# A change to a kernel

A Trainium2 kernel in raw Bass. Each change is traced through the code before it is run; then its result is given, and at the end why.

## The inputs

From the reference program:

~~~python
kernel_name = 'mk_sandwich_d2_jaxref_r8_d471f6'
~~~

The reference program's inputs, by name, type and shape:

~~~text
L0_attn_x: float32 [2, 1024, 128]
L0_attn_Wq: float32 [128, 128]
L0_attn_Wk: float32 [128, 128]
L0_attn_Wv: float32 [128, 128]
L0_attn_Wproj: float32 [128, 128]
L0_attn_bproj: float32 [128]
L0_attn_Wpre: float32 [128, 128]
L0_attn_bpre: float32 [128]
L0_attn_pi: float32 [1]
L0_ffn_router_weight: float32 [8, 128]
L0_ffn_ff_pre_act_weight: float32 [8, 512, 128]
L0_ffn_gate_weight: float32 [8, 512, 128]
L0_ffn_ff_post_act_weight: float32 [8, 128, 512]
L1_attn_Wq: float32 [128, 128]
L1_attn_Wk: float32 [32, 128]
L1_attn_Wv: float32 [32, 128]
L1_attn_Wo: float32 [128, 128]
L1_attn_E: float32 [255, 8]
L1_ffn_fc1_A: float32 [32, 128, 64]
L1_ffn_fc1_B: float32 [32, 64, 512]
L1_ffn_fc2_A: float32 [32, 512, 64]
L1_ffn_fc2_B: float32 [32, 64, 128]
L1_ffn_fc1_logits: float32 [32]
L1_ffn_fc2_logits: float32 [32]
~~~

## The kernel

This version passes the check below. Parts that the changes do not touch are left out, as marked.

~~~python
from contextlib import ExitStack, contextmanager
import concourse.bass as bass
from concourse import mybir
from concourse.alu_op_type import AluOpType as ALU
P = 128
B, N, C = 2, 1024, 128
TOK = B * N
NT = TOK // P
QT_N = N // P
H, DH = 16, 8
SPLIT = 3
KR = SPLIT * SPLIT * DH
E, DFF, TOPK = 8, 512, 2
CAP = -(-5 * TOK * TOPK // (4 * E))
FT = DFF // P
# ... lines 16 to 20 left out
SLOTS = CAP // P
HALF = CAP // 2
XC = C + E + 1
# ... lines 24 to 72 left out
def project(nc, tag, b, xn, wq, wk, wv, QT, KT, V, idf, qd, kd, s_near, s_rest, scale, pre, logits, later=None):
# ... lines 74 to 78 left out
    with phase(nc, tag) as ph:
# ... lines 80 to 92 left out
        with nc.Block() as block:
# ... lines 94 to 117 left out
            def _(act):
# ... lines 119 to 122 left out
                for c in range(2):
                    act.wait_ge(s_q, c + 1)
                    a(qparts[0][:, half(c)], psQ[:, c, :], ACT.Copy, scale=scale).then_inc(s_qhi, 1)
# ... lines 126 to 135 left out
                for t in range(QT_N):
                    act.wait_ge(s_l, 2 * t + 1)
                    a(L[:, t, 0:HN], psT[:, 0, :], ACT.Copy, scale=negpi[:, 0:1]).then_inc(s_even, 1)
            @block.vector
            def _(dve):
                v = nc.vector
                for c in range(2):
                    dve.wait_ge(s_qhi, c + 1)
                    v.scalar_tensor_tensor(out=rq[:, c, :], in0=psQ[:, c, :], scalar=scale, in1=qparts[0][:, half(c)],
# ... lines 145 to 186 left out
def attend_quads(nc, tag, b, QT, KT, V, L, attn, con, s_near, s_rest, fill=None):
    QUADS, J, GRP = H // 4, 4, 4
# ... lines 189 to 191 left out
    with phase(nc, tag) as ph:
# ... lines 193 to 201 left out
        psO = ph.pb("psO", [P, GRP * P])
# ... lines 203 to 205 left out
        with nc.Block() as block:
# ... lines 207 to 213 left out
            def _(pe):
# ... lines 215 to 222 left out
                def values(hq, qt, first):
# ... lines 224 to 229 left out
                    for kt in range(QT_N):
                        for j in range(J):
                            last = nc.tensor.matmul(psO[32 * j:32 * j + 32, (qt % GRP) * P:(qt % GRP + 1) * P], Vh[:, kt, j, :],
# ... lines 233 to 277 left out
            def _(dve):
# ... lines 279 to 286 left out
                def quad(hq, first=False):
                    for i in range(NTILE):
# ... lines 289 to 292 left out
                        nc.vector.tensor_tensor_reduce(out=Z[:, j, :], in0=psS[:, j % 2, :], in1=L[:, qt, :], scale=1.0, scalar=3e38,
# ... lines 294 to 321 left out
            def _(act):
                def copy_out(hq, o, first=False):
# ... lines 324 to 326 left out
                    nc.scalar.activation(Os[:], psO[:], ACT.Copy).then_inc(s_os, 1)
# ... lines 328 to 344 left out
def project_pair(nc, tag, xn, wq, wk, wv, QT, KT, V, idf, qd, kd, parts, s_near, scale, far):
# ... lines 346 to 348 left out
    with phase(nc, tag) as ph:
# ... lines 350 to 359 left out
        with nc.Block() as block:
# ... lines 361 to 392 left out
            def _(act):
# ... lines 394 to 399 left out
                for b in range(B):
                    for c in range(2):
                        n = 2 * b + c + 1
                        act.wait_ge(s_q, n)
                        a(qp[b][:, 0, half(c)], psQ[:, c, :], ACT.Copy, scale=scale).then_inc(s_qhi, 1)
# ... lines 405 to 414 left out
            def _(dve):
                v = nc.vector
                for b in range(B):
                    for c in range(2):
                        n = 2 * b + c + 1
                        dve.wait_ge(s_qhi, n)
                        v.scalar_tensor_tensor(out=rq[:, c, :], in0=psQ[:, c, :], scalar=scale, in1=qp[b][:, 0, half(c)],
# ... lines 422 to 450 left out
def attend_direct(nc, tag, QT, KT, V, attn, con, spare, EBT, scratch, qd, kd, parts, s_one, s_near, s_rest, s_last, s_parts):
    PB, J, GRP = (H // 4) * QT_N, 4, 4
# ... lines 453 to 477 left out
    with phase(nc, tag) as ph:
# ... lines 479 to 496 left out
        psO = ph.pb("psO", [P, GRP * P])
# ... lines 498 to 503 left out
        with nc.Block() as block:
            @block.tensor
            def _(pe):
# ... lines 507 to 566 left out
                def values(G, i):
# ... lines 568 to 574 left out
                    for j in range(J):
                        last = nc.tensor.matmul(psO[32 * j:32 * j + 32, (qt % GRP) * P:(qt % GRP + 1) * P], Vh[:, b, order(qt)[i], hq, :],
# ... lines 577 to 615 left out
            def _(dve):
                v = nc.vector
                def tile(G, j):
# ... lines 619 to 625 left out
                    v.tensor_tensor_reduce(out=Zb[:, G % ZR, j, 0:width], in0=psS[:, u % 2, 0:width], in1=A[:, u % AR, 0:width], scale=1.0,
# ... lines 627 to 638 left out
                def copy_out(c):
# ... lines 640 to 642 left out
                    v.tensor_copy(Os[:], psO[:]).then_inc(s_os, 1)
# ... lines 644 to 715 left out
                            gather(G * J + i // 2 + AHEAD)
            @block.sync
            def _(sp):
                def store(u):
                    sp.wait_ge(s_rows, u + 1)
                    if u >= QT_N:
                        sp.wait_ge(s_bias[u % AR], 16 * (u // AR))
                    sp.dma_start(scratch[u % QT_N][:, 0:REL], rows[u % RW]).then_inc(s_wr[u % RW], 16)
                def fetch(u):
                    qt = (u // J) % QT_N
                    sp.wait_ge(s_wr[u % RW], 16 * (u // RW + 1))
                    if u >= AR:
                        sp.wait_ge(s_h, u - AR + 1)
                    src = scratch[u % QT_N]
                    skew = bass.AP(src.tensor, src.offset + 255 - P * (qt - lo(qt) // P), [[BAND - 1, P], [1, hi(qt) - lo(qt)]])
                    sp.dma_start(A[:, u % AR, 0:hi(qt) - lo(qt)], skew).then_inc(s_bias[u % AR], 16)
                def part(n):
                    i, kr = n // 2, 2 * GKV * DH
                    if n % 2 == 0:
                        sp.dma_start(qd[1][i].rearrange("(d h) n -> h d n", d=DH), parts[0][:, i, :]).then_inc(s_parts, 16)
                    else:
                        sp.dma_start(kd[1][i, 0:kr, :].rearrange("(d v) n -> v d n", d=DH), parts[1][0:kr, i, :]).then_inc(s_parts, 16)
                for G in range(-4, GROUPS):
                    for j in range(J):
                        u = G * J + j + AHEAD
                        if j % 2 == 0 and 0 <= G < 3:
                            part(2 * G + j // 2)
                        if j % 2 and -3 <= G < 3:
                            n = 2 * (G + 3) + j // 2
                            if n < SPLIT:
                                query_rows(sp, QT[:, 0], qd[0], n, slice(J, 2 * J)).then_inc(s_rest, 16)
                            else:
                                n -= SPLIT
                                key_rows(sp, KT[:, 0], kd[0], n // SPLIT, n % SPLIT, slice(2, 2 * GKV), 2 * GKV).then_inc(s_rest, 16)
                        if j % 2 and 3 <= G < 6:
                            n = 2 * (G - 3) + j // 2
                            query_rows(sp, QT[:, 0], qd[0], n % SPLIT, slice((2 + n // SPLIT) * J, (3 + n // SPLIT) * J)).then_inc(s_last, 16)
                        if j == 3 and 6 <= G < 6 + NQ:
                            n = G - 6
                            if n == 0:
                                sp.wait_ge(s_parts, 16 * 2 * SPLIT)
                            query_rows(sp, QT[:, 1], qd[1], n // 4, slice(n % 4 * J, (n % 4 + 1) * J)).then_inc(s_load, 16)
                        if j == 3 and 6 + NQ <= G < 6 + NQ + NK:
                            n = G - 6 - NQ
                            key_rows(sp, KT[:, 1], kd[1], n // SPLIT, n % SPLIT, slice(0, 2 * GKV), 2 * GKV).then_inc(s_load, 16)
                        if 0 <= u < TILES:
                            store(u)
                        if 0 <= u - 2 < TILES:
                            fetch(u - 2)
                for i in range(AR):
                    sp.wait_ge(s_bias[i], 16 * (TILES // AR))
def sparse_experts(nc, tag, logits, xr, y, con, wp, wg, wo, W1, W2, primitives, logit_rows, logit_all, xin, ydr, s_init, s_y):
    full = [P, NT, E]
    flat = "p t e -> p (t e)"
    with phase(nc, tag) as ph:
        p, w, sel, key = (ph.sb(n, full) for n in "p w sel key".split())
        cand, pick = ph.sb("cand", full), ph.sb("pick", [P, TOPK, NT, E])
        r, r2 = ph.sb("r", [P, NT]), ph.sb("r2", [P, NT])
        wide = ph.sb("wide", [P, NT, E, HI])
        col, junk = ph.sb("col", [P, TOK]), ph.sb("junk", [P, TOK])
        ok, thr, cnt, hot, lo, unit, step, tmp = (ph.sb(n, [P, 1]) for n in "ok thr cnt hot lo unit step tmp".split())
        thrw, thrt = ph.sb("thrw", [P, P]), ph.sb("thrt", [P, E])
        gt, eq = ph.sb("gt", full), ph.sb("eq", full)
        gtb, eqb, keptb = ph.sb("gtb", full, BF16), ph.sb("eqb", full, BF16), ph.sb("keptb", full, BF16)
        tot, run = ph.sb("tot", [P, E, NT]), ph.sb("run", [P, E, NT])
        left = ph.sb("left", [P, E])
        rank = ph.sb("rank", full)
        idx = ph.sb("idx", [P, TOPK, NT], U32)
        lr, la = ph.sb("lr", [P, 2, KT_C]), ph.sb("la", [P, 2, 32])
        mx, sm = ph.sb("mx", [P, 2]), ph.sb("sm", [P, 2])
        (A1, s_a1), (B1, s_b1), (A2, s_a2), (B2, s_b2) = (
            (ph.sb(n, [P, KT_C, cols]), ph.sem(n)) for n, cols in (("A1", C), ("B1", DFF), ("A2", DFF), ("B2", C)))
        WP, WG = ph.sb("WP", [P, 2, DFF]), ph.sb("WG", [P, 2, DFF])
        WO = ph.sb("WO", [P, 2, FT, C])
        xe = ph.sb("xe", [P, 3, SLOTS, XC])
        he = ph.sb("he", [P, 2, CAP])
        sg = ph.sb("sg", [P, 2, HALF])
        ye = ph.sb("ye", [P, 2, FT, CAP])
        oe = ph.sb("oe", [P, 2, SLOTS, C])
        psA = ph.pb("psA", [P, 1024])
# ... lines 796 to 801 stand in the diff
        ps1, ps2 = psO[:, 0:512], psO[:, 512:1024]
        (s_own, s_exp, s_arg, s_wide, s_col, s_ok, s_n, s_thr, s_cmp, s_pre, s_kept, s_place) = (
            ph.sem(n) for n in "own exp arg wide col ok n thr cmp pre kept place".split())
        s_l, s_larg, s_lexp, s_sc, s_mm, s_w12 = (ph.sem(n) for n in "l larg lexp sc mm w12".split())
        s_idx, s_out = (ph.sem(n) for n in "idx out".split())
        s_w = [ph.sem("w0"), ph.sem("w1")]
        s_xe = [ph.sem(f"xe{i}") for i in range(3)]
        s_t, s_h, s_pg, s_sg, s_ye, s_o, s_oe, s_add = (ph.sem(n) for n in "t h pg sg ye o oe add".split())
        rev, jfac, onehot0, blk, sub, ones, sel16 = (con[n] for n in "rev jfac j blk below ones sel16".split())
        idf, dump, slot0, again = con["idf"], con["dump"], con["slot0"], con["again"]
        STAGES = 8
        ph.sems.append(s_init)
        kw = xr[:, :, C:C + E]
        units = [(f, half) for f in range(FT) for half in range(2)]
        NU = len(units)
        with nc.Block() as block:
            @block.sync
            def _(sp):
                def weights(e):
                    s = e % 2
                    sp.dma_start(WP[:, s, :], wp[e]).then_inc(s_w[s], 16)
                    sp.dma_start(WG[:, s, :], wg[e]).then_inc(s_w[s], 16)
                    sp.dma_start(WO[:, s], wo[e].rearrange("(f p) h -> p f h", p=P)).then_inc(s_w[s], 16)
                def rows(e):
                    sp.dma_start(xe[:, e % 3], xin[e * CAP:(e + 1) * CAP].rearrange("(p j) c -> p j c", j=SLOTS)).then_inc(s_xe[e % 3], 16)
                sp.dma_start(lr[:], logit_rows).then_inc(s_l, 16)
                sp.dma_start(la[:], logit_all).then_inc(s_l, 16)
                for dst, sem, src in ((A1, s_a1, primitives[0]), (B2, s_b2, primitives[3]), (B1, s_b1, primitives[1]), (A2, s_a2, primitives[2])):
                    sp.dma_start(dst[:], src.rearrange("(k p) n -> p k n", p=P)).then_inc(sem, 16)
                weights(0)
                weights(1)
                sp.wait_ge(s_out, TOPK * NT * 16)
                for e in range(3):
                    rows(e)
                for e in range(2, E):
                    sp.wait_ge(s_o, e - 1)
                    weights(e)
                    if e + 1 < E:
                        sp.wait_ge(s_add, SLOTS * 16 * (e - 1))
                        rows(e + 1)
                sp.wait_ge(s_add, SLOTS * 16 * E)
                for c in range(NCH):
                    sp.dma_start(y[:, c * TC:(c + 1) * TC, :], ydr[c * CH:(c + 1) * CH].rearrange("(t p) c -> p t c", p=P)).then_inc(s_y[c], 16)
            @block.vector
            def _(dve):
                v = nc.vector
                own = Chain(dve, s_own)
                ew = lambda a: spread(a[:].unsqueeze(2), full)
                own(v.reduce_max(r[:], logits[:], AX))
                v.tensor_tensor(p[:], logits[:], ew(r), ALU.subtract).then_inc(s_arg, 1)
                dve.wait_ge(s_exp, 1)
                own(v.reduce_sum(r[:], p[:], AX))
                own(v.reciprocal(r[:], r[:]))
                own(v.tensor_tensor(p[:], p[:], ew(r), ALU.mult))
                own(v.tensor_copy(cand[:], p[:]))
                for k in range(TOPK):
                    one = pick[:, k]
                    own(v.reduce_max(r[:], cand[:], AX))
                    own(v.tensor_tensor(one, cand[:], ew(r), ALU.is_equal))
                    own(v.tensor_tensor(one, one, spread(rev[:].unsqueeze(1), full), ALU.mult))
                    own(v.reduce_max(r[:], one, AX))
                    own(v.tensor_tensor(one, one, ew(r), ALU.is_equal))
                    own(v.scalar_tensor_tensor(out=cand[:], in0=one, scalar=-4.0, in1=cand[:], op0=ALU.mult, op1=ALU.add))
                own(v.tensor_tensor(sel[:], pick[:, 0], pick[:, 1], ALU.add))
                own(v.tensor_tensor(w[:], p[:], sel[:], ALU.mult))
                own(v.reduce_sum(r[:], w[:], AX))
                own(v.tensor_scalar(r[:], r[:], EPS_MOE, None, ALU.max))
                own(v.reciprocal(r[:], r[:]))
                own(v.tensor_tensor(w[:], w[:], ew(r), ALU.mult))
                own(v.tensor_scalar(cand[:], sel[:], -1.0, None, ALU.add))
                own(v.tensor_tensor(key[:], w[:], cand[:], ALU.add))
                v.tensor_copy(wide[:], spread(key[:].unsqueeze(3), [P, NT, E, HI])).then_inc(s_wide, 1)
                for c in range(4):
                    dve.wait_ge(s_col, c + 1)
                    own(v.tensor_copy(col[:, c * 512:(c + 1) * 512], wideT[c]))
                for st in range(STAGES):
                    if st == 0:
                        own(v.tensor_copy(thr[:], jfac[:, 0:1]))
                    elif st == 1:
                        own(v.tensor_tensor(thr[:], lo[:], jfac[:, 1:2], ALU.mult))
# ... lines 882 to 889 left out
                    v.tensor_scalar(ok[:], cnt[:], float(CAP), None, ALU.is_ge).then_inc(s_ok, 1)
                    dve.wait_ge(s_n, 2 * st + 1 if st < 2 else st + 3)
                    if st < 2:
                        own(v.tensor_scalar(hot[:], psN[:, 0:1], onehot0[:, 0:1], -1.0, ALU.subtract, ALU.add))
                        own(v.tensor_scalar(hot[:], hot[:], 0.0, None, ALU.is_equal))
                        v.tensor_tensor(hot[:], hot[:], thr[:], ALU.mult).then_inc(s_ok, 1)
                        dve.wait_ge(s_n, 2 * st + 2)
                        own(v.tensor_copy(lo[:], psN[:, 0:1]))
                    else:
                        own(v.tensor_scalar(tmp[:], psN[:, 0:1], -1.0, None, ALU.add))
                        own(v.scalar_tensor_tensor(out=lo[:], in0=tmp[:], scalar=step[:, 0:1], in1=lo[:], op0=ALU.mult, op1=ALU.add))
                v.tensor_copy(thrw[:], spread(lo[:], [P, P])).then_inc(s_thr, 1)
                dve.wait_ge(s_n, STAGES + 3)
                own(v.tensor_copy(thrt[:], psN[:, 0:E]))
                te = spread(thrt[:].unsqueeze(1), full)
                own(v.tensor_tensor(gt[:], key[:], te, ALU.is_gt))
                own(v.tensor_tensor(eq[:], key[:], te, ALU.is_equal))
                own(v.tensor_copy(gtb[:], gt[:]))
                v.tensor_copy(eqb[:], eq[:]).then_inc(s_cmp, 1)
                dve.wait_ge(s_pre, 1)
                own(v.tensor_copy(tot[:], psC.rearrange("p (t e) -> p e t", e=E)))
                own(v.reduce_sum(left[:], tot[:], AX))
                own(v.tensor_scalar(left[:], left[:], -1.0, float(CAP), ALU.mult, ALU.add))
                own(v.tensor_copy(tot[:], psR[:, 1, :].rearrange("p (t e) -> p e t", e=E)))
                own(v.tensor_tensor_scan(run[:].rearrange("p e t -> p (e t)"), again[:].rearrange("p e t -> p (e t)"),
                                         tot[:].rearrange("p e t -> p (e t)"), 0.0, ALU.mult, ALU.add))
                own(v.tensor_tensor(run[:], run[:], tot[:], ALU.subtract))
                own(v.tensor_tensor(rank[:], psR[:, 0, :].rearrange("p (t e) -> p t e", e=E), run[:].rearrange("p e t -> p t e"), ALU.add))
                own(v.tensor_tensor(rank[:], rank[:], spread(left[:].unsqueeze(1), full), ALU.is_lt))
                own(v.tensor_tensor(eq[:], eq[:], rank[:], ALU.mult))
                own(v.tensor_tensor(gt[:], gt[:], eq[:], ALU.add))
                own(v.tensor_tensor(gt[:], gt[:], sel[:], ALU.mult))
                v.tensor_copy(keptb[:], gt[:]).then_inc(s_kept, 1)
                own(v.tensor_tensor(w[:], w[:], gt[:], ALU.mult))
                own(v.reduce_sum(r2[:], w[:], AX))
                own(v.tensor_scalar(r2[:], r2[:], EPS_MOE, None, ALU.max))
                own(v.reciprocal(r2[:], r2[:]))
                own(v.tensor_tensor(kw, w[:], ew(r2), ALU.mult))
                dve.wait_ge(s_place, 1)
                own(v.tensor_copy(tot[:], psK[:, 1, :].rearrange("p (t e) -> p e t", e=E)))
                own(v.tensor_tensor_scan(run[:].rearrange("p e t -> p (e t)"), again[:].rearrange("p e t -> p (e t)"),
                                         tot[:].rearrange("p e t -> p (e t)"), 0.0, ALU.mult, ALU.add))
                own(v.tensor_tensor(run[:], run[:], tot[:], ALU.subtract))
                own(v.tensor_tensor(rank[:], psK[:, 0, :].rearrange("p (t e) -> p t e", e=E), run[:].rearrange("p e t -> p t e"), ALU.add))
                own(v.tensor_tensor(rank[:], rank[:], spread(slot0[:].unsqueeze(1), full), ALU.add))
                own(v.scalar_tensor_tensor(out=rank[:], in0=rank[:], scalar=dump[:, 0:1], in1=gt[:], op0=ALU.subtract, op1=ALU.mult))
                for k in range(TOPK):
                    own(v.tensor_tensor(cand[:], rank[:], pick[:, k], ALU.mult))
                    own(v.reduce_sum(r[:], cand[:], AX))
                    v.tensor_scalar(idx[:, k, :], r[:], dump[:, 0:1], None, ALU.add).then_inc(s_idx, 1)
                    dve.wait_ge(s_idx, k + 1)
                dve.wait_ge(s_l, 32)
                own(v.reduce_max(mx[:], la[:], AX))
                own(v.tensor_tensor(la[:], la[:], spread(mx[:].unsqueeze(2), [P, 2, 32]), ALU.subtract))
                v.tensor_tensor(lr[:], lr[:], spread(mx[:].unsqueeze(2), [P, 2, KT_C]), ALU.subtract).then_inc(s_larg, 1)
                dve.wait_ge(s_lexp, 2)
                own(v.reduce_sum(sm[:], la[:], AX))
                own(v.reciprocal(sm[:], sm[:]))
                own(v.tensor_tensor(lr[:], lr[:], spread(sm[:].unsqueeze(2), [P, 2, KT_C]), ALU.mult))
                dve.wait_ge(s_a1, 16)
                v.tensor_tensor(A1[:], A1[:], spread(lr[:, 0].unsqueeze(2), [P, KT_C, C]), ALU.mult).then_inc(s_sc, 1)
                dve.wait_ge(s_b2, 16)
                v.tensor_tensor(B2[:], B2[:], spread(lr[:, 1].unsqueeze(2), [P, KT_C, C]), ALU.mult).then_inc(s_sc, 1)
                dve.wait_ge(s_mm, 1)
                v.tensor_copy(W1[:], ps1).then_inc(s_w12, 1)
                dve.wait_ge(s_mm, 2)
                v.tensor_copy(junk[:, 0:DFF], ps2).then_inc(s_w12, 1)
                dve.wait_ge(s_mm, 3)
                v.tensor_copy(W2[:], ps1.rearrange("p (f c) -> p f c", c=C)).then_inc(s_w12, 1)
                def scale(e):
                    dve.wait_ge(s_o, e + 1)
                    if e >= 2:
                        dve.wait_ge(s_add, SLOTS * 16 * (e - 1))
                    v.tensor_tensor(oe[:, e % 2], psO[:, 0:CAP].rearrange("p (j c) -> p j c", c=C),
                                    spread(xe[:, e % 3, :, C + e:C + e + 1], [P, SLOTS, C]), ALU.mult).then_inc(s_oe, 1)
                for e in range(E):
                    for u, (f, half) in enumerate(units):
                        k = e * NU + u
                        dve.wait_ge(s_sg, k + 1)
                        if u == 0 and e >= 2:
# ... lines 970 to 978 stand in the diff
                nc.scalar.activation(p[:], p[:], ACT.Exp).then_inc(s_exp, 1)
                act.wait_ge(s_larg, 1)
                nc.scalar.activation(la[:], la[:], ACT.Exp).then_inc(s_lexp, 1)
                nc.scalar.activation(lr[:], lr[:], ACT.Exp).then_inc(s_lexp, 1)
                def turn(e):
                    act.wait_ge(s_t, e + 1)
                    if e >= 2:
                        act.wait_ge(s_pg, NU * (e - 1))
                    nc.scalar.activation(he[:, e % 2, :], psA[:, 0:CAP], ACT.Copy).then_inc(s_h, 1)
                turn(0)
                for e in range(E):
                    for u in range(NU):
                        k = e * NU + u
                        act.wait_ge(s_pg, k + 1)
                        if k >= 2:
                            act.wait_ge(s_ye, k - 1)
                        nc.scalar.activation(sg[:, k % 2, :], psG[:, k % 2, 0:HALF], ACT.Silu).then_inc(s_sg, 1)
                        if u == 4 and e + 1 < E:
                            turn(e + 1)
            @block.tensor
            def _(pe):
                pe.wait_ge(s_wide, 1)
                for c in range(4):
                    for t in range(4):
                        last = nc.tensor.transpose(wideT[c][:, t * P:(t + 1) * P], wide[:, c * 4 + t].rearrange("p e j -> p (e j)"), idf[:])
                    last.then_inc(s_col, 1)
                n = 0
                for st in range(STAGES):
                    n += 1
                    pe.wait_ge(s_ok, n)
                    nc.tensor.matmul(psN[:, 0:1], blk[:], ok[:], start=True, stop=True).then_inc(s_n, 1)
                    if st < 2:
                        n += 1
                        pe.wait_ge(s_ok, n)
                        nc.tensor.matmul(psN[:, 0:1], blk[:], hot[:], start=True, stop=True).then_inc(s_n, 1)
                pe.wait_ge(s_thr, 1)
                nc.tensor.matmul(psN[:, 0:E], thrw[:], sel16[:], start=True, stop=True).then_inc(s_n, 1)
                pe.wait_ge(s_cmp, 1)
                nc.tensor.matmul(psC, ones[:], gtb[:].rearrange(flat), start=True, stop=True)
                nc.tensor.matmul(psR[:, 0, :], sub[:], eqb[:].rearrange(flat), start=True, stop=True)
                nc.tensor.matmul(psR[:, 1, :], ones[:], eqb[:].rearrange(flat), start=True, stop=True).then_inc(s_pre, 1)
                pe.wait_ge(s_kept, 1)
                nc.tensor.matmul(psK[:, 0, :], sub[:], keptb[:].rearrange(flat), start=True, stop=True)
                nc.tensor.matmul(psK[:, 1, :], ones[:], keptb[:].rearrange(flat), start=True, stop=True).then_inc(s_place, 1)
                pe.wait_ge(s_sc, 1)
                pe.wait_ge(s_b1, 16)
                for k in range(KT_C):
                    last = nc.tensor.matmul(ps1, A1[:, k, :], B1[:, k, :], start=k == 0, stop=k == KT_C - 1)
                last.then_inc(s_mm, 1)
                pe.wait_ge(s_sc, 2)
                pe.wait_ge(s_a2, 16)
                for k in range(KT_C):
                    last = nc.tensor.matmul(ps2, B2[:, k, :], A2[:, k, :], start=k == 0, stop=k == KT_C - 1)
                last.then_inc(s_mm, 1)
                pe.wait_ge(s_w12, 2)
                for f in range(FT):
                    last = nc.tensor.transpose(ps1[:, f * C:(f + 1) * C], junk[:, f * P:(f + 1) * P], idf[:])
                last.then_inc(s_mm, 1)
                def turn(e):
                    pe.wait_ge(s_xe[e % 3], 16 * (e // 3 + 1))
                    if e:
                        pe.wait_ge(s_h, e)
                    for j in range(SLOTS):
                        last = nc.tensor.transpose(psA[:, j * P:(j + 1) * P], xe[:, e % 3, j, 0:C], idf[:])
                    last.then_inc(s_t, 1)
                def back(e):
                    pe.wait_ge(s_ye, NU * (e + 1))
                    if e:
                        pe.wait_ge(s_oe, e)
                    else:
# ... lines 1049 to 1057 stand in the diff
                    pe.wait_ge(s_w[e % 2], 48 * (e // 2 + 1))
                    for u, (f, half) in enumerate(units):
                        k = e * NU + u
                        if k >= 2:
                            pe.wait_ge(s_ye, k - 1)
# ... lines 1063 to 1069 stand in the diff
                back(E - 1)
            @block.gpsimd
            def _(pool):
                g = nc.gpsimd
                pool.wait_ge(s_init, 32)
                for k in range(TOPK):
                    pool.wait_ge(s_idx, k + 1)
                    for t in range(NT):
                        g.indirect_dma_start(out=xin[:], out_offset=bass.IndirectOffsetOnAxis(ap=idx[:, k, t:t + 1], axis=0),
                                             in_=xr[:, t, :], in_offset=None).then_inc(s_out, 16)
                for e in range(E):
                    pool.wait_ge(s_oe, e + 1)
# ... lines 1082 to 1091 stand in the diff
    own(last)
    for i in range(len(tiles)):
        last = nc.vector.bn_aggr(agg[:, i, :], stats[:, i, :])
    own(last)
    return nc.vector.tensor_scalar(sc[:, 0, :], agg[:, :, 1], EPS_LN, None, ALU.add)
def scales(nc, own, agg, sc):
    own(nc.vector.reciprocal(sc[:, 0, :], sc[:, 0, :]))
    return nc.vector.scalar_tensor_tensor(out=sc[:, 1, :], in0=agg[:, :, 0], scalar=-1.0, in1=sc[:, 0, :], op0=ALU.mult, op1=ALU.mult)
def centre(nc, own, w, mean):
    own(nc.vector.reduce_sum(mean[:], w[:], AX))
    own(nc.vector.tensor_scalar(mean[:], mean[:], 1.0 / C, None, ALU.mult))
    many = mean[:].unsqueeze(2) if len(w.shape) == 3 else mean[:]
    return nc.vector.tensor_tensor(w[:], w[:], spread(many, list(w.shape)), ALU.subtract)
def middle(nc, tag, attn, wo, bo, xn, X, xr, hT, rt, logits, idf):
    with phase(nc, tag) as ph:
        aT = ph.sb("aT", [P, 2, CH])
        stats, agg = ph.sb("stats", [P, 2, NCH, TC, 6]), ph.sb("agg", [P, 2, NCH, TC, 2])
        sc = ph.sb("sc", [P, 2, NCH, 2, TC])
        mean = ph.sb("mean", [P, 1])
        psT, psR, psL = ph.pb("psT", [P, 2, CH]), ph.pb("psR", [P, NCH, TC, C]), ph.pb("psL", [P, NT, E])
        (s_w, s_bo, s_xb, s_xc, s_t, s_aT, s_y, s_ax, s_sx, s_nx, s_xt, s_hT, s_l, s_own, s_ids) = (
            ph.sem(n) for n in "w bo xb xc t aT y ax sx nx xt hT l own ids".split())
        s_m, s_r = [ph.sem(f"m{k}") for k in range(2)], [ph.sem(f"r{k}") for k in range(2)]
        tiles = lambda c: slice(c * TC, (c + 1) * TC)
        with nc.Block() as block:
            @block.tensor
            def _(pe):
                def turn(c):
                    if c >= 2:
                        pe.wait_ge(s_aT, c - 1)
                    for t in range(TC):
                        last = nc.tensor.transpose(psT[:, c % 2, t * P:(t + 1) * P], attn[:, c * TC + t, :], idf[:])
                    last.then_inc(s_t, 1)
                def project_out(c):
                    pe.wait_ge(s_w, 1)
                    pe.wait_ge(s_aT, c + 1)
                    if c < 2:
                        pe.wait_ge(s_xb, c + 1)
                    else:
                        pe.wait_ge(s_xc, c - 1)
                    for t in range(TC):
                        nc.tensor.matmul(psR[:, c, t, :], aT[:, c % 2, t * P:(t + 1) * P], wo[:], start=True, stop=False)
                        last = nc.tensor.matmul(psR[:, c, t, :], idf[:], xn[:, c * TC + t, :], start=False, stop=True)
                    last.then_inc(s_y, 1)
                def columns(c):
                    pe.wait_ge(s_nx, c + 1)
                    if c < 2:
                        pe.wait_ge(s_aT, c + 3)
                    else:
                        pe.wait_ge(s_hT, c - 1)
                    for t in range(TC):
                        last = nc.tensor.transpose(psT[:, c % 2, t * P:(t + 1) * P], xr[:, c * TC + t, 0:C], idf[:])
                    last.then_inc(s_xt, 1)
                def route(c):
                    pe.wait_ge(s_hT, c + 1)
                    for t in range(c * TC, (c + 1) * TC):
                        last = nc.tensor.matmul(psL[:, t, :], hT[:, t * P:(t + 1) * P], rt[:], start=True, stop=True)
                    last.then_inc(s_l, 1)
                turn(0)
                turn(1)
                project_out(0)
                turn(2)
                project_out(1)
                turn(3)
                project_out(2)
                project_out(3)
                for c in range(NCH):
                    if c:
                        route(c - 1)
                    columns(c)
                route(NCH - 1)
            @block.scalar
            def _(act):
                a = nc.scalar.activation
                def evict(c):
                    act.wait_ge(s_t, c + 1)
                    if c >= 2:
                        act.wait_ge(s_y, c - 1)
                    a(aT[:, c % 2, :], psT[:, c % 2, :], ACT.Copy).then_inc(s_aT, 1)
                def root(c, k):
                    act.wait_ge(s_m[k], c + 1)
                    a(sc[:, k, c, 0, :], sc[:, k, c, 0, :], ACT.Sqrt).then_inc(s_r[k], 1)
                def normal_x(c):
                    act.wait_ge(s_sx, c + 1)
                    for t in range(TC):
                        last = a(xr[:, c * TC + t, 0:C], X[:, c * TC + t, :], ACT.Identity, scale=sc[:, 1, c, 0, t:t + 1], bias=sc[:, 1, c, 1, t:t + 1])
# ... lines 1178 to 1248 left out
def finish(nc, tag, attn, wo, X, hT, W1, W2, out_rows, idf):
    with phase(nc, tag) as ph:
        aT, xn = ph.sb("aT", [P, 2, CH]), ph.sb("xn", [P, 2, TC, C])
        g = ph.sb("g", [P, 2, FT, CH])
        stats, agg = ph.sb("stats", [P, 3, NCH, TC, 6]), ph.sb("agg", [P, 3, NCH, TC, 2])
        sc = ph.sb("sc", [P, 3, NCH, 2, TC])
        mean, means = ph.sb("mean", [P, 1]), ph.sb("means", [P, FT])
# ... lines 1256 to 1260 left out
        with nc.Block() as block:
            @block.tensor
            def _(pe):
# ... lines 1264 to 1284 left out
                def hidden(c, f):
                    k = c * FT + f
# ... lines 1287 to 1291 left out
                def down(c):
                    pe.wait_ge(s_w2, 1)
                    pe.wait_ge(s_g, (c + 1) * FT)
                    for t in range(TC):
                        for f in range(FT):
                            last = nc.tensor.matmul(psR[:, c, t, :], g[:, c % 2, f, t * P:(t + 1) * P], W2[:, f, :],
                                                    start=f == 0, stop=f == FT - 1)
# ... lines 1299 to 1320 left out
            def _(act):
# ... lines 1322 to 1330 left out
                def normal_x(c):
# ... lines 1332 to 1334 left out
                    for t in range(TC):
                        last = a(xn[:, c % 2, t, :], X[:, c * TC + t, :], ACT.Identity, scale=sc[:, 1, c, 0, t:t + 1], bias=sc[:, 1, c, 1, t:t + 1])
# ... lines 1337 to 1340 left out
                def gelu(c, f):
                    k = c * FT + f
# ... lines 1343 to 1363 left out
                for f in range(FT):
                    gelu(0, f)
                to_columns(3)
                for c in range(1, NCH):
                    for f in range(FT):
# ... lines 1369 to 1372 left out
                for t in range(TC):
                    last = a(xn[:, 0, t, :], psR[:, 0, t, :], ACT.Copy, scale=sc[:, 2, 0, 0, t:t + 1])
# ... lines 1375 to 1440 left out
def between(nc, tag, y, X, xn, ydr, s_y, w, wo, wk2, kb, EBT, wqkv1, wo1, far, band, scratch, zp, idb, QT, KT, fill_q, fill_k, s_fill, s_one):
    BT = BAND // P
    with phase(nc, tag) as ph:
# ... lines 1444 to 1452 left out
        with nc.Block() as block:
# ... lines 1454 to 1504 left out
            def _(act):
                a = nc.scalar.activation
                def normal(c, k, out, src, ready, done):
# ... lines 1508 to 1510 left out
                    for t in range(c * TC, (c + 1) * TC):
                        last = a(out[:, t, :], src[:, t, :], ACT.Identity, scale=sc[:, k, c, 0, t - c * TC:t - c * TC + 1],
# ... lines 1513 to 1528 left out
def sandwich(nc: bass.Bass, x, wqkv0, wpre, bpre, wproj, bproj, pi, router, moe_pre, moe_gate, moe_post,
# ... lines 1530 to 1539 left out
    W1, W2 = sb("W1", [P, DFF]), sb("W2", [P, FT, C])
# ... lines 1541 to 1553 left out
    zp = sb("zp", [P, SLOTS, XC])
# ... lines 1555 to 1557 left out
    with phase(nc, "a0") as ph:
# ... lines 1559 to 1563 left out
        with phase(nc, "load") as pl:
            s_x, s_in, s_pi, s_id, s_fold = [pl.sem(f"x{b}") for b in range(B)], pl.sem("in"), pl.sem("pi"), pl.sem("id"), pl.sem("fold")
            s_var, s_std, s_own = pl.sem("var"), pl.sem("std"), pl.sem("own")
            with nc.Block() as block:
                @block.sync
                def _(sp):
# ... lines 1570 to 1575 left out
                    sp.dma_start(xin[0:E * CAP].rearrange("(e p j) c -> p e (j c)", e=E, j=SLOTS),
                                 spread(zp[:].rearrange("p j c -> p (j c)").unsqueeze(1), [P, E, SLOTS * XC])).then_inc(s_init, 16)
# ... lines 1578 to 1613 left out
                def _(pool):
# ... lines 1615 to 1636 left out
                    g.iota(zp[:].bitcast(U32)[:, :, XC - 1], [[1, SLOTS]], base=TOK, channel_multiplier=SLOTS).then_inc(s_id, 1)
# ... lines 1638 to 1679 left out
    last = rel.shape[0] - 1
# ... lines 1681 to 1723 left out
~~~

## The check

Each version is built for the chip and then run in the instruction-level simulator with its race detector on. The run must end, and the outputs must be finite and agree with the reference within bounds. A version can fail by a data race, a semaphore race, a deadlock, NaN or inf, wrong values, a read of memory that it has not written, or a refusal by the build. The simulator fills memory that was never written with NaN and refuses most reads of bytes that still belong to an earlier tile.

## Change 1, to the kernel above

~~~diff
--- before.py
+++ after.py
@@ -796,6 +796,7 @@
         psP, psG = ph.pb("psP", [P, 2, 512]), ph.pb("psG", [P, 2, 512])
         psO = ph.pb("psO", [P, 1024])
         wideT = (psA[:, 0:512], psA[:, 512:1024], psP[:, 0, :], psP[:, 1, :])
+        lastO = psO[:, 0:C], psO[:, 512:512 + C], psA[:, 0:C], psA[:, 512:512 + C], psP[:, 0, 0:C]
         psN = psG[:, 0, 0:P]
         psC, psR = psG[:, 1, 0:P], psG[:, 1, P:3 * P].rearrange("p (a k) -> p a k", a=2)
         psK = psG[:, 0, P:3 * P].rearrange("p (a k) -> p a k", a=2)
@@ -970,9 +971,14 @@
                             dve.wait_ge(s_o, e - 1)
                         v.tensor_tensor(ye[:, e % 2, f, half * HALF:(half + 1) * HALF], psP[:, k % 2, 0:HALF], sg[:, k % 2, :],
                                         ALU.mult).then_inc(s_ye, 1)
-                        if u == 4 and e:
+                        if u == 3 and e:
                             scale(e - 1)
-                scale(E - 1)
+                for j in range(SLOTS):
+                    dve.wait_ge(s_o, E + j)
+                    if j == 0:
+                        dve.wait_ge(s_add, SLOTS * 16 * (E - 2))
+                    v.tensor_scalar(oe[:, (E - 1) % 2, j, :], lastO[j], xe[:, (E - 1) % 3, j, C + E - 1:C + E], None,
+                                    ALU.mult).then_inc(s_oe, 1)
             @block.scalar
             def _(act):
                 act.wait_ge(s_arg, 1)
@@ -1049,9 +1055,10 @@
                         pe.wait_ge(s_w12, 3)
                     for j in range(SLOTS):
                         for f in range(FT):
-                            last = nc.tensor.matmul(psO[:, j * C:(j + 1) * C], ye[:, e % 2, f, j * P:(j + 1) * P], WO[:, e % 2, f, :],
-                                                    start=f == 0, stop=f == FT - 1)
-                    last.then_inc(s_o, 1)
+                            last = nc.tensor.matmul(lastO[j] if e == E - 1 else psO[:, j * C:(j + 1) * C], ye[:, e % 2, f, j * P:(j + 1) * P],
+                                                    WO[:, e % 2, f, :], start=f == 0, stop=f == FT - 1)
+                        if e == E - 1 or j == SLOTS - 1:
+                            last.then_inc(s_o, 1)
                 turn(0)
                 for e in range(E):
                     pe.wait_ge(s_h, e + 1)
@@ -1063,7 +1070,7 @@
                         cols = he[:, e % 2, half * HALF:(half + 1) * HALF]
                         nc.tensor.matmul(psP[:, k % 2, 0:HALF], WP[:, e % 2, f * P:(f + 1) * P], cols, start=True, stop=True)
                         nc.tensor.matmul(psG[:, k % 2, 0:HALF], WG[:, e % 2, f * P:(f + 1) * P], cols, start=True, stop=True).then_inc(s_pg, 1)
-                        if u == 2 and e:
+                        if u == 1 and e:
                             back(e - 1)
                         if u == 4 and e + 1 < E:
                             turn(e + 1)
@@ -1082,10 +1089,11 @@
                     if e:
                         pool.wait_ge(s_add, SLOTS * 16 * e)
                     for j in range(SLOTS):
+                        if e == E - 1 and j:
+                            pool.wait_ge(s_oe, E + j)
                         ids = xe[:, e % 3, j, XC - 1:XC].bitcast(U32)
                         g.indirect_dma_start(out=ydr[:], out_offset=bass.IndirectOffsetOnAxis(ap=ids, axis=0),
                                              in_=oe[:, e % 2, j, :], in_offset=None, compute_op=ALU.add).then_inc(s_add, 16)
-                pool.wait_ge(s_add, SLOTS * 16 * E)
 def moments(nc, own, tiles, stats, agg, sc):
     for i, t in enumerate(tiles):
         last = nc.vector.bn_stats(stats[:, i, :], t)
~~~

### Trace

1. The hunks, in order.
   - Hunk 1: new tuple `lastO` of five [P,128] views: psO[0:128], psO[512:640], psA[0:128], psA[512:640], psP[:,0,0:128].
   - Hunk 2 (vector): `scale(e - 1)` moves from u==4 to u==3. `scale(E - 1)` becomes five `tensor_scalar`, each waiting on s_o, one also on s_add, each incrementing s_oe.
   - Hunk 3 (tensor): `back` targets `lastO[j]` for e==7 and increments s_o five times there, once otherwise.
   - Hunk 4 (tensor): `back(e - 1)` moves from u==2 to u==1.
   - Hunk 5 (pool): per-j waits on s_oe for the last expert; the final `pool.wait_ge(s_add, SLOTS * 16 * E)` is gone.

2. Constants. TOK=2048 and CAP=ceil(20480/32)=640, so SLOTS=5, HALF=320, NU=8. The tuple has five entries, matching SLOTS. With fp32 words, psA, psO, psP and psG take two 2 KiB banks each, eight in all. The `lastO` entries fall in O0, O1, A0, A1 and P0, five different banks. Each view is 512 bytes inside one bank, legal as a matmul output.

3. s_o count. For e=0..6, `if e == E - 1 or j == SLOTS - 1` fires only at j=4, giving values 1..7. For e=7 it fires on each j, giving 8..12. The increment is attached to the f==3 matmul, which carries stop. The vector tail waits for `E + j` = 8, 9, 10, 11, 12. Older readers are `scale(e)` at e+1 (1..7 for e=0..6), sync at e-1 (1..6) and the ye guard at e-1 (1..6). No old wait is met by a new increment ahead of its event, since all increments come from the tensor queue, whose matmuls complete in program order according to the Trainium skill's TensorE page.

4. Is each bank free when `back(7)` writes it?
   - psO: `if e: pe.wait_ge(s_oe, e)` waits for 7, which is `scale(6)` finished. That call sits in expert 7 at u==3, and it was the last psO reader.
   - psA: the last reader is the scalar engine's he copy for expert 7, the eighth s_h increment. The expert loop's `pe.wait_ge(s_h, e + 1)` at e=7 waits for 8, ahead of `back(7)`. No turn(8) exists, because `e + 1 < E` guards it.
   - psP bank 0: last written at k=62 and read by the vector ye product. `pe.wait_ge(s_ye, NU * (e + 1))` waits for 64, so both final products are done.
   All three are closed by waits on completion.

5. Can tensor writes and vector reads meet in one bank in the tail? At j=0 vector reads O0 while tensor may write O1, A0, A1 or P0. At j=1 it reads O1, which tensor has left after the ninth s_o increment. Each bank receives a single four-matmul group with start at f==0, and no later group enters it. The scalar engine's last PSUM reads are of psG (sg for k=63), and s_ye=64 follows them. No collision and no has_written clearing of a live group.

6. Operands of the new `tensor_scalar`. The input is PSUM [P,128]; the scalar is `xe[:, 7 % 3 = 1, j, C + 7 : C + 8]`, column 135 of 137, shape [P,1]. The old form at e=7 read slot 1 and column C+e=135, broadcast over C, so the value is the same. The id column is 136, untouched. The output `oe[:, 1, j, :]` is [P,128] in SBUF. Only one tensor input is from PSUM, and a pointer scalar is allowed by the Trainium skill's VectorE page. One mult with no second op gives the same product. The xe slot 1 load for expert 7 was awaited by tensor's turn(7) on s_xe, and s_o orders vector behind it.

7. Overwriting oe slot 1. Its previous contents came from `scale(5)` and are read by pool's adds for e=5. At j==0 vector waits s_add for 5*16*6=480, and that wait precedes all five writes in the queue. Could adds of expert 6 help reach 480 early? Pool's `pool.wait_ge(s_add, SLOTS * 16 * e)` at e=6 demands 480 before issuing any of them. So 480 means exactly experts 0..5 landed.

8. Pool side. s_oe is 1..7 from `scale(0..6)`, then 8..12. Pool at e=7 waits 8, then s_add 560, issues j=0, then waits 9, 10, 11, 12 before j=1..4. Each add reads oe j only after its own product completed. Tensor's waits on s_oe stop at 7, unaffected. The ydr adds of one expert overlap as they did; a token has one slot per expert, and the iota ids for empty slots start at TOK and differ. The new waits only space these adds out.

9. Removed pool wait. Who observes the last adds? Sync has `sp.wait_ge(s_add, SLOTS * 16 * E)` = 640, the full total 8*5*16, before copying ydr to y. That covers the data. The clearing of phase semaphores is in left-out lines. Sync itself cannot leave the block before 640, and s_out is likewise incremented by pool DMAs with sync as its only printed waiter. On the printed lines, no increment is left unobserved at the end.

10. The moved `back` at u==1, traced for e=1. Tensor issues k=8, then at k=9 waits s_ye 8 and issues it, then `back(0)` waits s_ye 8 and s_w12 3. The s_w12 increments precede the vector expert loop. Vector meanwhile does ye k=8..11 and then `scale(0)` at u==3. ye k=11 needs tensor's k=11, which needs s_ye 10; ye k=8 and 9 do not depend on `scale(0)`, so this advances. `scale(0)` then needs s_o 1, already issued before k=10.
    Middle, e=4: `back(3)` waits s_oe 3, i.e. `scale(2)` in expert 3 at u==3, before any expert-4 ye. `scale(3)` waits s_add 80*2=160, pool's experts 0 and 1, fed by s_oe 2. Last, e=7: `back(6)` waits s_ye 56 and s_oe 6, from `scale(5)` in expert 6; `scale(6)` waits s_add 400. No cycle.

11. Loads against the earlier `back`. Sync's weights(e) waits s_o e-1, the end of `back(e-2)`, now in expert e-1 at u==1. All WP/WG matmuls of expert e-2 were issued before it on the same in-order queue, so slot e%2 is free. rows(e+1) still waits s_add 80*(e-1), whose pool adds come after `scale(e-2)`, the last use of that xe slot. turn(e+1) at u==4 needs that load, and `scale(e-2)` ran in expert e-1, so it is reachable. ye slot reuse keeps `dve.wait_ge(s_o, e - 1)` at u==0.

12. Tail progress: `back(7)` has only its opening waits, so s_o reaches 12; vector needs s_add 480, which pool reaches from s_oe 6; pool then reaches 640 and sync finishes. Weighing all: the riskiest new access is the last expert's output in psA and psP bank 0, closed by `pe.wait_ge(s_h, e + 1)` at 8 and `pe.wait_ge(s_ye, NU * (e + 1))` at 64. The remaining doubt is the unseen semaphore clearing after the removed pool wait, where sync's 640 stands in. The forecast is that the version will pass.

Verdict before the run: it passes the check (chance of passing: 90 in 100).

### Result

The version passed the check. It also gave the right result on a Trainium2 chip.

## Why change 1 passed

A near version failed with a data race:

~~~text
PsumBankConflict: PSUM bank conflict (core 0): DVE READ(x1_psO) and the earlier PE WRITE(x1_psO) both use PSUM bank 6, partitions 0-31, and nothing orders them: the earlier instruction is PE instruction #5218 and engine DVE is only synchronized with PE instructions through #5208.
Prior Instruction I-10885 :  PE Matmult out=[dt.float32@x1_psO_set+384:[[1024, 128], [1, 128]]] in=[dt.float32@x1_WO_set+640:[[1024, 128], [1, 128]], dt.float32@x1_ye_set+3584:[[5120, 128], [1, 128]]] start_tensor_calc=False stop_tensor_calc=False tile_size=(128, 128) tile_position=(0, 0) 
[cut]
~~~

From that version to this one:

~~~diff
--- before.py
+++ after.py
@@ -797,4 +797,5 @@
         psO = ph.pb("psO", [P, 1024])
         wideT = (psA[:, 0:512], psA[:, 512:1024], psP[:, 0, :], psP[:, 1, :])
+        lastO = psO[:, 0:C], psO[:, 512:512 + C], psA[:, 0:C], psA[:, 512:512 + C], psP[:, 0, 0:C]
         psN = psG[:, 0, 0:P]
         psC, psR = psG[:, 1, 0:P], psG[:, 1, P:3 * P].rearrange("p (a k) -> p a k", a=2)
@@ -977,5 +978,5 @@
                     if j == 0:
                         dve.wait_ge(s_add, SLOTS * 16 * (E - 2))
-                    v.tensor_scalar(oe[:, (E - 1) % 2, j, :], psO[:, j * C:(j + 1) * C], xe[:, (E - 1) % 3, j, C + E - 1:C + E], None,
+                    v.tensor_scalar(oe[:, (E - 1) % 2, j, :], lastO[j], xe[:, (E - 1) % 3, j, C + E - 1:C + E], None,
                                     ALU.mult).then_inc(s_oe, 1)
             @block.scalar
@@ -1055,6 +1056,6 @@
                     for j in range(SLOTS):
                         for f in range(FT):
-                            last = nc.tensor.matmul(psO[:, j * C:(j + 1) * C], ye[:, e % 2, f, j * P:(j + 1) * P], WO[:, e % 2, f, :],
-                                                    start=f == 0, stop=f == FT - 1)
+                            last = nc.tensor.matmul(lastO[j] if e == E - 1 else psO[:, j * C:(j + 1) * C], ye[:, e % 2, f, j * P:(j + 1) * P],
+                                                    WO[:, e % 2, f, :], start=f == 0, stop=f == FT - 1)
                         if e == E - 1 or j == SLOTS - 1:
                             last.then_inc(s_o, 1)
~~~

In the tail, `back(E - 1)` now increments s_o after each j, so vector starts reading slot 0 while tensor still computes the later slots. That is safe only if they touch different PSUM banks. `lastO` ensures it: its five views lie in five 2 KiB banks, and both `lastO[j] if e == E - 1` and the vector `tensor_scalar` on `lastO[j]` use them.

The near version kept `psO[:, j * C:(j + 1) * C]` in both places. Slots 0 to 3 fill one bank there. Its message names a PE write at psO+384, which is j=3; WO+640 and ye+3584 both give f=1 of slot buffer 1. DVE was synchronized only through #5208. If PE numbers rise by one per matmul, #5208 is j=0, f=3, so the reader is likely j=0, released at s_o 8; the cut message does not show it. The rule of one engine per bank and quadrant at a time comes from the message and the PSUM page.

The borrowed banks are free: `pe.wait_ge(s_h, e + 1)` at 8 ends the psA read, `pe.wait_ge(s_ye, NU * (e + 1))` at 64 ends the psP reads, and `pe.wait_ge(s_oe, e)` at 7 ends the psO read. This version was also right on a chip.

The trace in hindsight. The forecast was right. Steps 2, 4 and 5 decide it: five banks, each free before tensor writes it, each released to vector by its own s_o value 8 to 12.

Step 9 has one false sentence: "On the printed lines, no increment is left unobserved at the end". The increments of `s_y[c]` on the final y copies have no waiter in the printed lines; `s_y` is passed to `between`, whose body is left out. The pass is unaffected. Step 11 wrongly calls `scale(e-2)` the last use of that xe slot: pool's adds for expert e-2 read their `ids` from the same slot afterwards. The wait of `rows(e + 1)` on s_add at 80*(e-1) covers those adds too, so its conclusion stands. The other counts, recomputed, hold.

Step 12 left open the semaphore clearing in left-out lines; the result shows no fault from it in the simulator's run, and the chip run gave right values.

To carry over. When one completion signal per tile is split into one per slice so that a reader overlaps the writing matmuls, check that slices in flight together lie in different PSUM banks, and that each borrowed bank's last reader is awaited before the first write.
